# A change to a kernel

A Trainium2 kernel in Tile. Each change is traced through the code before it is run; then its result is given, and at the end why.

## The inputs

From the reference program:

~~~python
kernel_name = 'mk_conv_preact_d2_conv_nchw32_4fd965'
def setup_inputs(seed: int = 0):
    np.random.seed(seed)
    _w = jnp.asarray
    def _rec_inputs():
        import jax
        import jax.numpy as jnp
        _gk = jax.random.key(seed)
        x = -0.00033 + 1 * jax.random.normal(jax.random.fold_in(_gk, 1), (8, 32, 252, 252), jnp.float32)
        return x
    x = _rec_inputs()
    def _L0_conv_setup():
        import jax, jax.numpy as jnp
        import numpy as np
        key = jax.random.key(seed)
        k1, k2 = jax.random.split(key)
        x = jax.random.normal(k1, (8, 32, 252, 252), dtype=jnp.float32)
        weight = jax.random.normal(k2, (32, 32, 5, 5), dtype=jnp.float32)
        return {'x': x, 'weight': weight}
    _L0_conv_all = _L0_conv_setup()
    _L0_conv_in = {k: v for k, v in _L0_conv_all.items() if k in ('weight', )}
    del _L0_conv_all
    def _L1_conv_setup():
        import jax, jax.numpy as jnp
        import numpy as np
        key = jax.random.key(seed)
        k1, k2 = jax.random.split(key)
        x = jax.random.normal(k1, (8, 32, 252, 252), dtype=jnp.float32)
        weight = jax.random.normal(k2, (32, 32, 5, 5), dtype=jnp.float32)
        return {'x': x, 'weight': weight}
    _L1_conv_all = _L1_conv_setup()
    _L1_conv_in = {k: v for k, v in _L1_conv_all.items() if k in ('weight', )}
    del _L1_conv_all
    return {
        "x": x,
        "L0_conv_weight": _L0_conv_in["weight"],
        "L1_conv_weight": _L1_conv_in["weight"],
    }
~~~

## The kernel

This version passes the check below. Lines that stand in the diff are not repeated here, as marked.

~~~python
from contextlib import ExitStack
import concourse.bass as bass
import concourse.tile as tile
from concourse import mybir
from concourse.masks import make_identity
from concourse._compat import with_exitstack
F32 = mybir.dt.float32
BF16 = mybir.dt.bfloat16
# ... lines 9 to 17 stand in the diff
    B, C, H, W = x.shape
    K = w0.shape[1]
    assert (C, K, H, W) == (32, 5, 252, 252)
    NB = H // 2
# ... lines 22 to 28 stand in the diff
    NPIX = NB * NB
    PIECE = 1134
# ... lines 31 to 37 stand in the diff
    vpool = ctx.enter_context(tc.tile_pool(name="vpool", bufs=1))
    cpool = ctx.enter_context(tc.tile_pool(name="cpool", bufs=2))
    wpool = ctx.enter_context(tc.tile_pool(name="wpool", bufs=3))
    opool = ctx.enter_context(tc.tile_pool(name="opool", bufs=2))
# ... lines 42 to 205 stand in the diff
        v.tensor_add(u[:, 1], u[:, 3], g1)
# ... lines 207 to 378 stand in the diff
    import concourse.bacc as _bacc
    import concourse.tile as _tile
    from concourse import mybir as _mybir
    from concourse.bass_utils import run_bass_kernel_spmd as _run
    laid = {
        "x": _np.ascontiguousarray(inputs["x"]),
        "L0_conv_weight": _np.ascontiguousarray(_np.transpose(inputs["L0_conv_weight"], (1, 2, 3, 0))),
        "L1_conv_weight": _np.ascontiguousarray(_np.transpose(inputs["L1_conv_weight"], (1, 2, 3, 0))),
    }
    nc = _bacc.Bacc("TRN2", target_bir_lowering=False, num_devices=1)
    arrays, args = {}, []
    for name, a in laid.items():
        arrays[f"in_{name}_dram"] = a
        args.append(nc.dram_tensor(f"in_{name}_dram", a.shape, _mybir.dt.from_np(a.dtype), kind="ExternalInput").ap())
    for i, (shape, dtype) in enumerate(_OUTS):
        dt = _mybir.dt.from_np(_np.dtype(dtype))
        args.append(nc.dram_tensor(f"out_{i}_dram", shape, dt, kind="ExternalOutput").ap())
    with _tile.TileContext(nc) as tc:
        tile_conv_preact_x2(tc, *args)
    r = _run(nc, [arrays], core_ids=[0])
    got = tuple(r.results[0][f"out_{i}_dram"] for i in range(len(_OUTS)))
    return got[0]
~~~

## The check

Each version is built for the chip and then run in the instruction-level simulator with its race detector on. The run must end, and the outputs must be finite and agree with the reference within bounds. A version can fail by a data race, a semaphore race, a deadlock, NaN or inf, wrong values, a read of memory that it has not written, or a refusal by the build. The simulator fills memory that was never written with NaN and refuses most reads of bytes that still belong to an earlier tile. Tile gives a tile its slot at its first write; tiles of one tag take their slots in the order in which the code first writes them, while other ready work may be reordered; a deadlock over slots is found when the kernel is built.

## Change 1, to the kernel above

~~~diff
--- before.py
+++ after.py
@@ -9,9 +9,11 @@
 AF = mybir.ActivationFunctionType
 ALU = mybir.AluOpType
 AX = mybir.AxisListType
+E = mybir.EngineType
 P = 128
 Q = 32
 EPS = 1e-5
+SLOT = 15.3
 @with_exitstack
 def tile_conv_preact_x2(ctx: ExitStack, tc: tile.TileContext, x: bass.AP, w0: bass.AP, w1: bass.AP, out: bass.AP):
     nc = tc.nc
@@ -22,7 +24,6 @@
     NT = 4
     ROWS = 4 * NT
     NCH = 8
-    HALF = 10
     WIN = (NB + 2, NB + 3)
     WOUT = (NB, NB + 1)
     WMAX = WIN[1]
@@ -31,7 +32,7 @@
     NPIECE = NPIX // PIECE
     NU = 6 * 3 * P
     const = ctx.enter_context(tc.tile_pool(name="const", bufs=1))
-    xpool = ctx.enter_context(tc.tile_pool(name="xpool", bufs=3))
+    xpool = ctx.enter_context(tc.tile_pool(name="xpool", bufs=2))
     spool = ctx.enter_context(tc.tile_pool(name="spool", bufs=2))
     ypool = ctx.enter_context(tc.tile_pool(name="ypool", bufs=9))
     tpool = ctx.enter_context(tc.tile_pool(name="tpool", bufs=5))
@@ -42,164 +43,201 @@
     small = ctx.enter_context(tc.tile_pool(name="small", bufs=2))
     dram = ctx.enter_context(tc.tile_pool(name="dram", bufs=1, space=bass.MemoryType.DRAM))
     psum = ctx.enter_context(tc.tile_pool(name="psum", bufs=4, space=bass.MemoryType.PSUM))
+    V, A, G, T, S = nc.vector, nc.scalar, nc.gpsimd, nc.tensor, nc.sync
+    stt = V.scalar_tensor_tensor
+    table = []
+    def at(t: float, fn, *args, **kw):
+        table.append((t, len(table), fn, args, kw))
     def ps_tile(name: str):
         return psum.tile([P, 2, 512], F32, tag="ps", name=name)
     def quad(cp: int, rp: int) -> slice:
         q = 2 * cp + rp
         return slice(q * Q, (q + 1) * Q)
+    quads = [(cp, rp) for cp in range(2) for rp in range(2)]
     halves = [slice(0, 64), slice(64, 128)]
-    copy = nc.scalar.copy
     def runs(rows):
         got = []
-        for at, r in enumerate(rows):
+        for i, r in enumerate(rows):
             if got and r == got[-1][1] + 2 * got[-1][2]:
                 got[-1][2] += 1
             else:
-                got.append([at, r, 1])
+                got.append([i, r, 1])
         return got
     def image_row(r: int) -> int:
         if r < 0:
             return -r if r == -1 else 0
         return {252: 250, 253: 249, 254: 2, 255: 3, 256: 3}.get(r, r)
-    xs = {}
-    def load(b: int, c: int, h: int):
-        t = xpool.tile([P, HALF, 256], F32, tag="xs", name=f"xs_{b}_{c}_{h}")
-        q0 = c * ROWS + h * 8
-        for cp in range(2):
-            for rp in range(2):
-                rows = [image_row(2 * (q0 + i) - 3 + rp) for i in range(HALF)]
-                for at, r, n in runs(rows):
-                    nc.sync.dma_start(
-                        t[quad(cp, rp), at : at + n, 1 - cp : 1 - cp + W], x[b, :, r : r + 2 * n - 1 : 2, :]
-                    )
-        copy(t[0:64, :, 0:255:254], t[0:64, :, 2:251:248])
-        copy(t[64:128, :, 252:253], t[64:128, :, 250:251])
-        copy(t[64:128, :, 254:255], t[64:128, :, 2:3])
-        xs[b, c, h] = t
-    wraw = []
-    for l, w in enumerate((w0, w1)):
-        t = ypool.tile([P, K, K, C], F32, tag="y", name=f"wraw{l}")
+    xs, xtail = {}, {}
+    def load(b: int, c: int, lo: int, n: int):
+        if lo == ROWS:
+            xtail[b] = small.tile([P, 2, 256], F32, tag="xtail", name=f"xtail_{b}")
+        elif lo == 0:
+            xs[b, c] = xpool.tile([P, ROWS, 256], F32, tag="xs", name=f"xs_{b}_{c}")
+        t = xtail[b] if lo == ROWS else xs[b, c][:, lo : lo + n]
+        q0 = c * ROWS + lo
+        for cp, rp in quads:
+            rows = [image_row(2 * (q0 + i) - 3 + rp) for i in range(n)]
+            for i, r, m in runs(rows):
+                S.dma_start(t[quad(cp, rp), i : i + m, 1 - cp : 1 - cp + W], x[b, :, r : r + 2 * m - 1 : 2, :])
+    def borders(b: int, c: int, lo: int, n: int):
+        t = xtail[b] if lo == ROWS else xs[b, c][:, lo : lo + n]
+        G.tensor_copy(t[0:64, :, 0:255:254], t[0:64, :, 2:251:248])
+        G.tensor_copy(t[64:128, :, 252:253], t[64:128, :, 250:251])
+        G.tensor_copy(t[64:128, :, 254:255], t[64:128, :, 2:3])
+    def parts(b: int, c: int):
+        if (b, c) == (0, 1):
+            return ((0, 2), (2, 6), (8, 8))
+        return ((0, 8), (8, 8)) + (((ROWS, 2),) if c == NCH - 1 else ())
+    ident = const.tile([P, P], F32, tag="ident", name="ident")
+    member = const.tile([P, C // 2], F32, tag="member", name="member")
+    member2 = const.tile([P, C // 2], F32, tag="member2", name="member2")
+    avg = {}
+    coef = const.tile([P, 5], F32, tag="coef", name="coef")
+    eye = const.tile([P, Q], F32, tag="eye", name="eye")
+    resid = const.tile([P, 6, Q], F32, tag="resid", name="resid")
+    def matrices():
+        avg_yy = const.tile([P, 4, C // 2, 2], F32, tag="avg_yy", name="avg_yy")
+        avg_sy = const.tile([P, 4, C // 2, 2], F32, tag="avg_sy", name="avg_sy")
+        avg_ss = const.tile([P, C // 2, 8], F32, tag="avg_ss", name="avg_ss")
+        V.tensor_reduce(member, ident.rearrange("p (g j) -> p g j", j=8), axis=AX.X, op=ALU.add)
         for q in range(4):
-            nc.scalar.dma_start(t[q * Q : (q + 1) * Q], w)
-        wraw.append(t)
-    ident = const.tile([P, P], F32, tag="ident", name="ident")
-    make_identity(nc, ident)
-    member = const.tile([P, C // 2], F32, tag="member", name="member")
-    avg_yy = const.tile([P, 4, C // 2, 2], F32, tag="avg_yy", name="avg_yy")
-    avg_sy = const.tile([P, 4, C // 2, 2], F32, tag="avg_sy", name="avg_sy")
-    avg_ss = const.tile([P, C // 2, 8], F32, tag="avg_ss", name="avg_ss")
-    nc.vector.tensor_reduce(member, ident.rearrange("p (g j) -> p g j", j=8), axis=AX.X, op=ALU.add)
-    for q in range(4):
-        for e in range(2):
-            nc.vector.tensor_scalar(avg_sy[:, q, :, e], member, 1.0 / 8, None, ALU.mult)
-    for j in range(8):
-        nc.vector.tensor_scalar(avg_ss[:, :, j], member, 1.0 / 8, None, ALU.mult)
-    member2 = const.tile([P, C // 2], F32, tag="member2", name="member2")
-    nc.vector.tensor_reduce(
-        member2, ident.rearrange("p (q g e) -> p g q e", q=4, e=2), axis=AX.XY, op=ALU.add
-    )
-    for q in range(4):
-        for e in range(2):
-            nc.vector.tensor_scalar(avg_yy[:, q, :, e], member2, 1.0 / 8, None, ALU.mult)
-    avg_yy = avg_yy.rearrange("p q g e -> p (q g e)")
-    avg_sy = avg_sy.rearrange("p q g e -> p (q g e)")
-    avg_ss = avg_ss.rearrange("p g j -> p (g j)")
-    coef = const.tile([P, 5], F32, tag="coef", name="coef")
-    for i, v in enumerate((1.0, -3.0, 3.0, 6.0, -1.0)):
-        nc.vector.memset(coef[:, i : i + 1], v)
-    def stats_tile(b: int, l: int):
+            for e in range(2):
+                V.tensor_scalar(avg_sy[:, q, :, e], member, 1.0 / 8, None, ALU.mult)
+        for j in range(8):
+            V.tensor_scalar(avg_ss[:, :, j], member, 1.0 / 8, None, ALU.mult)
+        V.tensor_reduce(member2, ident.rearrange("p (q g e) -> p g q e", q=4, e=2), axis=AX.XY, op=ALU.add)
+        for q in range(4):
+            for e in range(2):
+                V.tensor_scalar(avg_yy[:, q, :, e], member2, 1.0 / 8, None, ALU.mult)
+        avg["yy"] = avg_yy.rearrange("p q g e -> p (q g e)")
+        avg["sy"] = avg_sy.rearrange("p q g e -> p (q g e)")
+        avg["ss"] = avg_ss.rearrange("p g j -> p (g j)")
+        for i, v in enumerate((1.0, -3.0, 3.0, 6.0, -1.0)):
+            V.memset(coef[:, i : i + 1], v)
+    GR = ((0.25, -1 / 6, -1 / 6, 1 / 24, 1 / 24, 0.0), (0.0, -1 / 6, 1 / 6, 1 / 12, -1 / 12, 0.0))
+    def residual(eng):
+        V.tensor_reduce(eye, ident.rearrange("p (q o) -> p o q", o=Q), axis=AX.X, op=ALU.add)
+        for cp, rp in quads:
+            for k in range(6):
+                eng.tensor_scalar(resid[quad(cp, rp), k, :], eye[quad(cp, rp), :], GR[1 - rp][k], None, ALU.mult)
+    stats, norm = {}, {}
+    def begin_sums(b: int, l: int):
         n = (NPIECE, NCH)[l]
-        return (
+        stats[b, l] = (
             small.tile([P, 2, n], F32, tag=f"acc{l}", name=f"acc_{b}_{l}"),
             small.tile([P, 1], F32, tag=f"negk{l}", name=f"negk_{b}_{l}"),
         )
-    stats, norm = {}, {}
-    def sums(b: int, l: int, i: int, n: int, src, same, junk):
+    def first_sum(b: int, l: int, i: int, n: int, src, junk, reduce: bool = False):
         if i == 0:
-            stats[b, l] = stats_tile(b, l)
+            begin_sums(b, l)
         acc, negk = stats[b, l]
-        nc.scalar.activation(same, src, AF.Identity, accum_out=acc[:, 0, i : i + 1])
+        if reduce:
+            V.tensor_reduce(acc[:, 0, i : i + 1], src, axis=AX.X, op=ALU.add)
+        else:
+            A.activation(junk, src, AF.Identity, accum_out=acc[:, 0, i : i + 1])
         if i == 0:
-            nc.vector.tensor_scalar(negk, acc[:, 0, 0:1], -1.0 / n, None, ALU.mult)
-        nc.scalar.activation(junk, src, AF.Square, bias=negk, accum_out=acc[:, 1, i : i + 1])
-    def input_stats(b: int, i: int):
+            V.tensor_scalar(negk, acc[:, 0, 0:1], -1.0 / n, None, ALU.mult)
+    def second_sum(b: int, l: int, i: int, src, junk):
+        acc, negk = stats[b, l]
+        A.activation(junk, src, AF.Square, bias=negk, accum_out=acc[:, 1, i : i + 1])
+    pieces = {}
+    def load_piece(b: int, i: int):
         src = x[b].rearrange("ch h w -> (ch h w)").rearrange("(p n) -> p n", p=P)
-        t = spool.tile([P, PIECE], F32, tag="st", name=f"st_{b}_{i}")
-        nc.sync.dma_start(t, src[:, i * PIECE : (i + 1) * PIECE])
-        sums(b, 0, i, PIECE, t, t, t)
-    def finish_stats(b: int, l: int):
+        if b == 0:
+            t = ypool.tile([P, PIECE], F32, tag="y", name=f"st_{b}_{i}")
+        else:
+            t = spool.tile([P, PIECE], F32, tag="st", name=f"st_{b}_{i}")
+        S.dma_start(t, src[:, i * PIECE : (i + 1) * PIECE])
+        pieces[b, i] = t
+    def piece_sums(b: int, i: int, reduce: bool = False):
+        t = pieces.pop((b, i))
+        first_sum(b, 0, i, PIECE, t, t, reduce)
+        second_sum(b, 0, i, t, t)
+    def tiny(name: str, b: int, l: int, n: int = 1):
+        return small.tile([P, n], F32, tag=name, name=f"{name}_{b}_{l}")
+    chain = {}
+    def moments(b: int, l: int):
         acc, negk = stats.pop((b, l))
-        own, other = ((avg_ss, avg_sy), (avg_yy, None))[l]
-        def s(name: str, n: int = 1):
-            return small.tile([P, n], F32, tag=name, name=f"{name}_{b}_{l}")
-        tot = s("tot", 2)
-        nc.vector.tensor_reduce(tot, acc, axis=AX.X, op=ALU.add)
-        mv = s("mv", 2)
-        nc.vector.tensor_scalar(mv, tot, 1.0 / NPIX, None, ALU.mult)
-        dk = s("dk")
-        nc.vector.tensor_add(dk, mv[:, 0:1], negk)
-        nvar = s("nvar")
-        nc.vector.scalar_tensor_tensor(nvar, dk, dk, mv[:, 1:2], ALU.mult, ALU.subtract)
+        tot = tiny("tot", b, l, 2)
+        V.tensor_reduce(tot, acc, axis=AX.X, op=ALU.add)
+        mv = tiny("mv", b, l, 2)
+        V.tensor_scalar(mv, tot, 1.0 / NPIX, None, ALU.mult)
+        dk = tiny("dk", b, l)
+        V.tensor_add(dk, mv[:, 0:1], negk)
+        nvar = tiny("nvar", b, l)
+        stt(nvar, dk, dk, mv[:, 1:2], ALU.mult, ALU.subtract)
+        chain[b, l] = [mv, nvar]
+    def group_mean(b: int, l: int):
+        mv = chain[b, l][0]
         pm = ps_tile(f"pm_{b}_{l}")
-        nc.tensor.matmul(pm[:, 0, 0:1], own, mv[:, 0:1], start=True, stop=True)
-        if other is not None:
-            nc.tensor.matmul(pm[:, 1, 0:1], other, mv[:, 0:1], start=True, stop=True)
-        mean = s("mean", 2)
-        n = 1 if other is None else 2
-        nc.vector.tensor_copy(mean[:, 0:n], pm[:, 0:n, 0])
-        dev = s("dev")
-        nc.vector.tensor_sub(dev, mv[:, 0:1], mean[:, 0:1])
-        sq = s("sq")
-        nc.vector.scalar_tensor_tensor(sq, dev, dev, nvar, ALU.mult, ALU.subtract)
+        T.matmul(pm[:, 0, 0:1], avg[("ss", "yy")[l]], mv[:, 0:1], start=True, stop=True)
+        if l == 0:
+            T.matmul(pm[:, 1, 0:1], avg["sy"], mv[:, 0:1], start=True, stop=True)
+        chain[b, l].append(pm)
+    def deviations(b: int, l: int):
+        mv, nvar, pm = chain[b, l]
+        n = 2 - l
+        mean = tiny("mean", b, l, 2)
+        V.tensor_copy(mean[:, 0:n], pm[:, 0:n, 0])
+        m = tiny(f"means{l}", b, l, 5)
+        V.tensor_scalar(m, coef, mean[:, n - 1 : n], None, ALU.mult)
+        dev = tiny("dev", b, l)
+        V.tensor_sub(dev, mv[:, 0:1], mean[:, 0:1])
+        sq = tiny("sq", b, l)
+        stt(sq, dev, dev, nvar, ALU.mult, ALU.subtract)
+        norm[b, l] = [None, m]
+        chain[b, l] = [sq]
+    def group_var(b: int, l: int):
         pv = ps_tile(f"pv_{b}_{l}")
-        nc.tensor.matmul(pv[:, 0, 0:1], own if other is None else other, sq, start=True, stop=True)
-        var = s("var")
-        nc.vector.tensor_scalar(var, pv[:, 0, 0:1], EPS, None, ALU.add)
-        std = s("std")
-        nc.scalar.activation(std, var, AF.Sqrt)
-        inv = s("inv")
-        nc.vector.reciprocal(inv, std)
-        fix = s("fix")
-        nc.vector.tensor_mul(fix, inv, inv)
-        nc.vector.tensor_mul(fix, fix, var)
-        nc.vector.tensor_scalar(fix, fix, -0.5, 1.5, ALU.mult, ALU.add)
-        rstd = s(f"rstd{l}")
-        nc.vector.tensor_mul(rstd, inv, fix)
-        m = s(f"means{l}", 5)
-        nc.vector.tensor_scalar(m, coef, mean[:, n - 1 : n], None, ALU.mult)
-        norm[b, l] = (rstd, m)
-    eye = const.tile([P, Q], F32, tag="eye", name="eye")
-    nc.vector.tensor_reduce(eye, ident.rearrange("p (q o) -> p o q", o=Q), axis=AX.X, op=ALU.add)
-    G = ((0.25, -1 / 6, -1 / 6, 1 / 24, 1 / 24, 0.0), (0.0, -1 / 6, 1 / 6, 1 / 12, -1 / 12, 0.0))
-    resid = const.tile([P, 6, Q], F32, tag="resid", name="resid")
-    for cp in range(2):
-        for rp in range(2):
-            for k in range(6):
-                nc.vector.tensor_scalar(
-                    resid[quad(cp, rp), k, :], eye[quad(cp, rp), :], G[1 - rp][k], None, ALU.mult
-                )
-    udram = []
-    scaled = {}
-    def transform_weights(l: int):
+        T.matmul(pv[:, 0, 0:1], avg[("sy", "yy")[l]], chain[b, l][0], start=True, stop=True)
+        chain[b, l] = [pv]
+    def variance(b: int, l: int):
+        var = tiny("var", b, l)
+        V.tensor_scalar(var, chain[b, l][0][:, 0, 0:1], EPS, None, ALU.add)
+        std = tiny("std", b, l)
+        A.activation(std, var, AF.Sqrt)
+        chain[b, l] = [var, std]
+    def inverse(b: int, l: int):
+        var, std = chain.pop((b, l))
+        inv = tiny("inv", b, l)
+        V.reciprocal(inv, std)
+        fix = tiny("fix", b, l)
+        V.tensor_mul(fix, inv, inv)
+        V.tensor_mul(fix, fix, var)
+        V.tensor_scalar(fix, fix, -0.5, 1.5, ALU.mult, ALU.add)
+        rstd = tiny(f"rstd{l}", b, l)
+        V.tensor_mul(rstd, inv, fix)
+        norm[b, l][0] = rstd
+    def finish_stats(t: float, b: int, l: int):
+        at(t, moments, b, l)
+        at(t + 0.95, group_mean, b, l)
+        at(t + 1.8, deviations, b, l)
+        at(t + 3.5, group_var, b, l)
+        at(t + 4.6, variance, b, l)
+        at(t + 5.8, inverse, b, l)
+    udram, uraw, wraw, scaled = {}, {}, {}, {}
+    def load_weights(l: int, eng):
+        t = ypool.tile([P, K, K, C], F32, tag="y", name=f"wraw{l}")
+        for q in range(4):
+            eng.dma_start(t[q * Q : (q + 1) * Q], (w0, w1)[l])
+        wraw[l] = t
+    def transform_weights(l: int, v):
         blocks = ypool.tile([P, 3, 3, P], F32, tag="y", name=f"blocks{l}")
-        nc.vector.memset(blocks, 0.0)
-        for cp in range(2):
-            for rp in range(2):
-                for cq in range(2):
-                    for rq in range(2):
-                        rr = [i for i in range(3) if 0 <= 2 * i - rp + rq < K]
-                        cc = [i for i in range(3) if 0 <= 2 * i - cp + cq < K]
-                        a, e = 2 * rr[0] - rp + rq, 2 * cc[0] - cp + cq
-                        n, m = len(rr), len(cc)
-                        at = (2 * cq + rq) * Q
-                        for i in range(n):
-                            nc.vector.tensor_copy(
-                                blocks[quad(cp, rp), rr[0] + i, cc[0] : cc[0] + m, at : at + Q],
-                                wraw[l][quad(cp, rp), a + 2 * i, e : e + 2 * m - 1 : 2, :],
-                            )
-        u = wpool.tile([P, 6, 3, P], F32, tag="u", name=f"u_{l}")
+        v.memset(blocks, 0.0)
+        for cp, rp in quads:
+            for cq, rq in quads:
+                rr = [i for i in range(3) if 0 <= 2 * i - rp + rq < K]
+                cc = [i for i in range(3) if 0 <= 2 * i - cp + cq < K]
+                a, e = 2 * rr[0] - rp + rq, 2 * cc[0] - cp + cq
+                n, m = len(rr), len(cc)
+                to = (2 * cq + rq) * Q
+                for i in range(n):
+                    v.tensor_copy(
+                        blocks[quad(cp, rp), rr[0] + i, cc[0] : cc[0] + m, to : to + Q],
+                        wraw[l][quad(cp, rp), a + 2 * i, e : e + 2 * m - 1 : 2, :],
+                    )
+        u = wpool.tile([P, 6, 3, P], F32, tag="u", name=f"uraw{l}")
         g2, g1, g0 = (blocks[:, i] for i in range(3))
-        v = nc.vector
         v.tensor_scalar(u[:, 0], g0, 0.25, None, ALU.mult)
         v.tensor_copy(u[:, 5], g2)
         v.tensor_add(u[:, 3], g0, g2)
@@ -207,172 +245,251 @@
         v.tensor_scalar(u[:, 1], u[:, 1], -1 / 6, None, ALU.mult)
         v.tensor_sub(u[:, 2], g1, u[:, 3])
         v.tensor_scalar(u[:, 2], u[:, 2], 1 / 6, None, ALU.mult)
-        v.scalar_tensor_tensor(g0, g2, 4.0, g0, ALU.mult, ALU.add)
-        v.scalar_tensor_tensor(u[:, 3], g1, 2.0, g0, ALU.mult, ALU.add)
+        v.tensor_scalar(g2, g2, 4.0, None, ALU.mult)
+        v.tensor_add(g0, g0, g2)
+        v.tensor_scalar(g1, g1, 2.0, None, ALU.mult)
+        v.tensor_add(u[:, 3], g0, g1)
         v.tensor_scalar(u[:, 3], u[:, 3], 1 / 24, None, ALU.mult)
-        v.scalar_tensor_tensor(u[:, 4], g1, -2.0, g0, ALU.mult, ALU.add)
+        v.tensor_sub(u[:, 4], g0, g1)
         v.tensor_scalar(u[:, 4], u[:, 4], 1 / 24, None, ALU.mult)
+        uraw[l] = u
+    def keep_weights(l: int):
         d = dram.tile([P, NU], F32, tag=f"ud{l}", name=f"ud{l}")
-        nc.scalar.dma_start(d, u.rearrange("p k c q -> p (k c q)"))
-        udram.append(d)
-        scaled[0, l] = u
+        A.dma_start(d, uraw[l].rearrange("p k c q -> p (k c q)"))
+        udram[l] = d
     def fetch_weights(b: int, l: int):
         u = wpool.tile([P, 6, 3, P], F32, tag="u", name=f"u_{b}_{l}")
-        nc.sync.dma_start(u.rearrange("p k c q -> p (k c q)"), udram[l])
+        S.dma_start(u.rearrange("p k c q -> p (k c q)"), udram[l])
         scaled[b, l] = u
+    def add_residual(eng, u, ks):
+        for cp, rp in quads:
+            to = (2 * (1 - cp) + (1 - rp)) * Q
+            dst = u[quad(cp, rp), ks, 1 + cp, to : to + Q]
+            eng.tensor_add(dst, dst, resid[quad(cp, rp), ks])
     def scale_weights(b: int, l: int):
-        u = scaled[b, l]
-        flat = u.rearrange("p k c q -> p (k c q)")
-        nc.scalar.activation(flat, flat, AF.Copy, scale=norm[b, l][0])
-        for cp in range(2):
-            for rp in range(2):
-                at = (2 * (1 - cp) + (1 - rp)) * Q
-                dst = u[quad(cp, rp), :, 1 + cp, at : at + Q]
-                nc.gpsimd.tensor_add(dst, dst, resid[quad(cp, rp)])
+        flat = scaled[b, l].rearrange("p k c q -> p (k c q)")
+        A.activation(flat, flat, AF.Copy, scale=norm[b, l][0])
+    def first_weights():
+        u = scaled[0, 0] = wpool.tile([P, 6, 3, P], F32, tag="u", name="u_0_0")
+        for ks in (slice(2, 5, 2), slice(1, 4, 2), slice(0, 6, 5)):
+            V.tensor_scalar(u[:, ks], uraw[0][:, ks], norm[0, 0][0], None, ALU.mult)
+            add_residual(V, u, ks)
     ts = {}
     ytile, ytail = {}, {}
-    def transform(b: int, l: int, c: int):
+    def transform(t0: float, b: int, l: int, c: int, late: float = 0):
         wi = WIN[l]
-        v = vpool.tile([P, ROWS, wi], F32, tag="v", name=f"v_{b}_{l}_{c}")
-        u1 = vpool.tile([P, NT, wi], F32, tag="u1", name=f"u1_{b}_{l}_{c}")
-        u2 = vpool.tile([P, NT, wi], F32, tag="u2", name=f"u2_{b}_{l}_{c}")
-        stt = nc.vector.scalar_tensor_tensor
-        if l == 0:
-            for h in range(2):
-                t = xs.pop((b, c, h))[:, :, 0:256:2]
-                nc.vector.tensor_sub(v[:, 8 * h : 8 * h + 8], t[:, 2:10], t[:, 0:8])
-                for i, u in ((1, u1), (2, u2)):
-                    stt(u[:, 2 * h : 2 * h + 2], t[:, i : i + 5 : 4], -4.0, t[:, i + 2 : i + 7 : 4], ALU.mult, ALU.add)
-        else:
-            t = ytile[b, c]
-            nxt = ytile[b, c + 1] if c + 1 < NCH else ytail[b]
-            nc.vector.tensor_sub(v[:, 0 : ROWS - 2], t[:, 2:ROWS], t[:, 0 : ROWS - 2])
-            nc.vector.tensor_sub(v[:, ROWS - 2 : ROWS], nxt[:, 0:2], t[:, ROWS - 2 : ROWS])
+        got = {}
+        def differences():
+            v = vpool.tile([P, ROWS, wi], F32, tag="v", name=f"v_{b}_{l}_{c}")
+            u1 = vpool.tile([P, NT, wi], F32, tag="u1", name=f"u1_{b}_{l}_{c}")
+            u2 = vpool.tile([P, NT, wi], F32, tag="u2", name=f"u2_{b}_{l}_{c}")
+            if l == 0:
+                t = xs.pop((b, c))[:, :, 0:256:2]
+                nxt = (xs[b, c + 1] if c + 1 < NCH else xtail[b])[:, :, 0:256:2]
+            else:
+                t = ytile[b, c]
+                nxt = ytile[b, c + 1] if c + 1 < NCH else ytail[b]
+            V.tensor_sub(v[:, 0 : ROWS - 2], t[:, 2:ROWS], t[:, 0 : ROWS - 2])
             stt(u1, t[:, 1:ROWS:4], -4.0, t[:, 3:ROWS:4], ALU.mult, ALU.add)
             stt(u2[:, 0 : NT - 1], t[:, 2 : ROWS - 4 : 4], -4.0, t[:, 4:ROWS:4], ALU.mult, ALU.add)
+            V.tensor_sub(v[:, ROWS - 2 : ROWS], nxt[:, 0:2], t[:, ROWS - 2 : ROWS])
             stt(u2[:, NT - 1], t[:, ROWS - 2], -4.0, nxt[:, 0], ALU.mult, ALU.add)
-        t24 = tpool.tile([P, 2, NT, wi], F32, tag="t", name=f"t24_{b}_{l}_{c}")
-        t13 = tpool.tile([P, 2, NT, wi], F32, tag="t", name=f"t13_{b}_{l}_{c}")
-        t05 = tpool.tile([P, NT, 2, wi], F32, tag="t", name=f"t05_{b}_{l}_{c}")
-        vt = v.rearrange("p (t i) w -> p t i w", i=4)
-        nc.vector.tensor_sub(t24[:, 0], u2, u1)
-        stt(t24[:, 1], vt[:, :, 1], -2.0, vt[:, :, 2], ALU.mult, ALU.add)
-        stt(t13[:, 0], u2, norm[b, l][1][:, 3:4], u1, ALU.add, ALU.add)
-        stt(t13[:, 1], vt[:, :, 1], 2.0, vt[:, :, 2], ALU.mult, ALU.add)
-        stt(t05, vt[:, :, 0:2], -4.0, vt[:, :, 2:4], ALU.mult, ALU.add)
-        ts[b, l, c] = (t24, t13, t05)
-    def conv(b: int, l: int, c: int):
+            got.update(v=v.rearrange("p (t i) w -> p t i w", i=4), u1=u1, u2=u2)
+        def points24():
+            t = tpool.tile([P, 2, NT, wi], F32, tag="t", name=f"t24_{b}_{l}_{c}")
+            V.tensor_sub(t[:, 0], got["u2"], got["u1"])
+            stt(t[:, 1], got["v"][:, :, 1], -2.0, got["v"][:, :, 2], ALU.mult, ALU.add)
+            ts[b, l, c] = {0: t}
+        def points13():
+            t = tpool.tile([P, 2, NT, wi], F32, tag="t", name=f"t13_{b}_{l}_{c}")
+            stt(t[:, 0], got["u2"], norm[b, l][1][:, 3:4], got["u1"], ALU.add, ALU.add)
+            stt(t[:, 1], got["v"][:, :, 1], 2.0, got["v"][:, :, 2], ALU.mult, ALU.add)
+            ts[b, l, c][1] = t
+        def points05():
+            t = tpool.tile([P, NT, 2, wi], F32, tag="t", name=f"t05_{b}_{l}_{c}")
+            stt(t, got["v"][:, :, 0:2], -4.0, got["v"][:, :, 2:4], ALU.mult, ALU.add)
+            ts[b, l, c][2] = t
+        at(t0, differences)
+        at(t0 + 3.6, points24)
+        at(t0 + 4.9 + late, points13)
+        at(t0 + 6.2, points05)
+    def conv(t0: float, b: int, l: int, c: int, nth: int):
         wo = WOUT[l]
         n = NT * wo
-        t24, t13, t05 = ts.pop((b, l, c))
-        u = scaled[b, l]
-        m = norm[b, l][1]
-        stt = nc.vector.scalar_tensor_tensor
-        def products(ks, rhs, name):
-            ps = ps_tile(f"{name}_{b}_{l}_{c}")
-            for e, k in enumerate(ks):
-                dst = ps[:, e, 0:n].rearrange("p (t w) -> p t w", t=NT)
-                for i in range(3):
-                    nc.tensor.matmul(
-                        dst, u[:, k, 2 - i, :], rhs[e][:, :, i : i + wo], start=(i == 0), stop=(i == 2)
-                    )
-            return ps
-        y = ypool.tile([P, ROWS, (WMAX, wo)[l]], F32, tag="y", name=f"y_{b}_{l}_{c}")
-        cols = slice(1, 1 + wo) if l == 0 else slice(0, wo)
-        def yrow(i: int):
-            return y[:, i:ROWS:4, cols]
+        got = {}
+        def product(k: int):
+            which, e = {2: (0, 0), 4: (0, 1), 1: (1, 0), 3: (1, 1), 0: (2, 0), 5: (2, 1)}[k]
+            if e == 0:
+                got[which] = ps_tile(f"m{which}_{b}_{l}_{c}")
+            ps, u, t = got[which], scaled[b, l], ts[b, l, c][which]
+            rhs = t[:, :, e] if which == 2 else t[:, e]
+            dst = ps[:, e, 0:n].rearrange("p (t w) -> p t w", t=NT)
+            for i in range(3):
+                T.matmul(dst, u[:, k, 2 - i, :], rhs[:, :, i : i + wo], start=(i == 0), stop=(i == 2))
         def rows(a):
             return a.rearrange("p (t w) -> p t w", t=NT)
-        ps24 = products((2, 4), (t24[:, 0], t24[:, 1]), "m24")
-        d = cpool.tile([P, 2, n], F32, tag="d", name=f"d_{b}_{l}_{c}")
-        nc.scalar.activation(d[:, 0], ps24[:, 0, 0:n], AF.Identity, bias=m[:, 1:2])
-        nc.scalar.activation(d[:, 1], ps24[:, 1, 0:n], AF.Identity, bias=m[:, 0:1])
-        ps13 = products((1, 3), (t13[:, 0], t13[:, 1]), "m13")
-        s = vpool.tile([P, 2, n], F32, tag="s", name=f"s_{b}_{l}_{c}")
-        nc.vector.tensor_add(s, ps13[:, :, 0:n], d)
-        nc.vector.tensor_sub(d, ps13[:, :, 0:n], d)
-        stt(yrow(1), rows(d[:, 1]), 2.0, rows(d[:, 0]), ALU.mult, ALU.add)
-        stt(yrow(2), rows(s[:, 1]), 4.0, rows(s[:, 0]), ALU.mult, ALU.add)
-        nc.vector.tensor_add(s[:, 0], s[:, 0], s[:, 1])
-        stt(d[:, 0], d[:, 1], 8.0, d[:, 0], ALU.mult, ALU.add)
-        ps05 = products((0, 5), (t05[:, :, 0], t05[:, :, 1]), "m05")
-        stt(yrow(0), rows(ps05[:, 0, 0:n]), m[:, 2:3], rows(s[:, 0]), ALU.add, ALU.add)
-        stt(yrow(3), rows(ps05[:, 1, 0:n]), m[:, 3:4], rows(d[:, 0]), ALU.add, ALU.add)
-        if l == 0:
-            keep(b, c, y)
-        else:
-            store(b, c, y)
-    def keep(b: int, c: int, y):
-        ytile[b, c] = y
+        def yrow(i: int):
+            cols = slice(1, 1 + wo) if l == 0 else slice(0, wo)
+            return got["y"][:, i:ROWS:4, cols]
+        def evacuate(e: int):
+            if e == 0:
+                got["d"] = cpool.tile([P, 2, n], F32, tag="d", name=f"d_{b}_{l}_{c}")
+            m = norm[b, l][1]
+            A.activation(got["d"][:, e], got[0][:, e, 0:n], AF.Identity, bias=m[:, (1, 0)[e] : (2, 1)[e]])
+        def sums():
+            got["s"] = vpool.tile([P, 2, n], F32, tag="s", name=f"s_{b}_{l}_{c}")
+            V.tensor_add(got["s"], got[1][:, :, 0:n], got["d"])
+        def differences():
+            V.tensor_sub(got["d"], got[1][:, :, 0:n], got["d"])
+        def middle():
+            s, d = got["s"], got["d"]
+            got["y"] = ypool.tile([P, ROWS, (WMAX, wo)[l]], F32, tag="y", name=f"y_{b}_{l}_{c}")
+            if l == 0:
+                ytile[b, c] = got["y"]
+            stt(yrow(1), rows(d[:, 1]), 2.0, rows(d[:, 0]), ALU.mult, ALU.add)
+            stt(yrow(2), rows(s[:, 1]), 4.0, rows(s[:, 0]), ALU.mult, ALU.add)
+            V.tensor_add(s[:, 0], s[:, 0], s[:, 1])
+            stt(d[:, 0], d[:, 1], 8.0, d[:, 0], ALU.mult, ALU.add)
+        def outer():
+            m = norm[b, l][1]
+            stt(yrow(0), rows(got[2][:, 0, 0:n]), m[:, 2:3], rows(got["s"][:, 0]), ALU.add, ALU.add)
+            stt(yrow(3), rows(got[2][:, 1, 0:n]), m[:, 3:4], rows(got["d"][:, 0]), ALU.add, ALU.add)
+        for i, k in enumerate((2, 4, 1, 3, 0, 5)):
+            at(t0 + 2.55 * i, product, k)
+        at(t0 + 3.5, evacuate, 0)
+        at(t0 + 6.2, evacuate, 1)
+        at(t0 + 10.2, sums)
+        at(t0 + 11.4, differences)
+        at(t0 + 12.6, middle)
+        at(t0 + SLOT, outer)
+        (keep if l == 0 else store)(t0 + SLOT + 1.5, b, c, got)
+    def keep(t0: float, b: int, c: int, got):
         lo, hi = (1 if c == 0 else 0), (ROWS - 1 if c == NCH - 1 else ROWS)
-        inner = y[:, lo:hi, 1 : 1 + NB]
-        junk = vpool.tile([P, ROWS, NB], BF16, tag="junk", name=f"junk_{b}_{c}")
-        sums(b, 1, c, (hi - lo) * NB, inner, junk[:, lo:hi], junk[:, lo:hi])
-        copy(y[:, :, 0:1], y[:, :, 1:2])
-        copy(y[0:64, :, NB + 1 : NB + 2], y[0:64, :, NB : NB + 1])
-        copy(y[64:128, :, NB + 1 : NB + 2], y[64:128, :, NB - 1 : NB])
-        copy(y[:, :, NB + 2 : NB + 3], y[:, :, 2:3])
-        if c == 0:
-            copy(y[:, 0, :], y[:, 1, :])
-            t = small.tile([P, 2, WMAX], F32, tag="ytail", name=f"ytail_{b}")
-            copy(t, y[:, 2:4, :])
-            ytail[b] = t
-        if c == NCH - 1:
-            for cp in range(2):
-                copy(y[quad(cp, 0), ROWS - 1, :], y[quad(cp, 0), ROWS - 2, :])
-                copy(y[quad(cp, 1), ROWS - 1, :], y[quad(cp, 1), ROWS - 3, :])
-    def store(b: int, c: int, y):
-        for h in range(2):
-            o = opool.tile([P, 4, 2 * WOUT[1]], F32, tag="o", name=f"o_{b}_{c}_{h}")
+        def stat(which: int):
+            src = got["y"][:, lo:hi, 1 : 1 + NB]
+            if which == 0:
+                got["junk"] = vpool.tile([P, ROWS, NB], BF16, tag="junk", name=f"junk_{b}_{c}")
+                first_sum(b, 1, c, (hi - lo) * NB, src, got["junk"][:, lo:hi])
+            else:
+                second_sum(b, 1, c, src, got["junk"][:, lo:hi])
+        def reflect():
+            y, copy = got["y"], A.copy
+            copy(y[:, :, 0:1], y[:, :, 1:2])
+            copy(y[0:64, :, NB + 1 : NB + 2], y[0:64, :, NB : NB + 1])
+            copy(y[64:128, :, NB + 1 : NB + 2], y[64:128, :, NB - 1 : NB])
+            copy(y[:, :, NB + 2 : NB + 3], y[:, :, 2:3])
+            if c == 0:
+                copy(y[:, 0, :], y[:, 1, :])
+                t = ytail[b] = small.tile([P, 2, WMAX], F32, tag="ytail", name=f"ytail_{b}")
+                copy(t, y[:, 2:4, :])
+            if c == NCH - 1:
+                for cp in range(2):
+                    copy(y[quad(cp, 0), ROWS - 1, :], y[quad(cp, 0), ROWS - 2, :])
+                    copy(y[quad(cp, 1), ROWS - 1, :], y[quad(cp, 1), ROWS - 3, :])
+        at(t0, stat, 0)
+        at(t0 + 2.7, stat, 1)
+        at(t0 + 5.5, reflect)
+    def store(t0: float, b: int, c: int, got):
+        def interleave(h: int):
+            o = got["o", h] = opool.tile([P, 4, 2 * WOUT[1]], F32, tag="o", name=f"o_{b}_{c}_{h}")
             for s in range(2):
                 for cp in range(2):
-                    copy(o[halves[s], :, cp::2], y[halves[cp], 8 * h + 4 * s : 8 * h + 4 * s + 4, :])
+                    A.copy(o[halves[s], :, cp::2], got["y"][halves[cp], 8 * h + 4 * s : 8 * h + 4 * s + 4, :])
+        def send(h: int):
+            o = got.pop(("o", h))
             for s in range(2):
                 for rp in range(2):
                     r = 2 * (c * ROWS + 8 * h + 4 * s) - 1 + rp
                     use = [i for i in range(4) if 0 <= r + 2 * i < H]
                     if not use:
                         continue
-                    i, n = use[0], len(use)
+                    i, m = use[0], len(use)
                     q = 2 * s + rp
-                    nc.scalar.dma_start(
-                        out[b, :, r + 2 * i : r + 2 * i + 2 * n - 1 : 2, :],
-                        o[q * Q : (q + 1) * Q, i : i + n, 1 : 1 + W],
+                    S.dma_start(
+                        out[b, :, r + 2 * i : r + 2 * i + 2 * m - 1 : 2, :], o[q * Q : (q + 1) * Q, i : i + m, 1 : 1 + W]
                     )
+        at(t0, interleave, 0)
+        at(t0 + 2.7, send, 0)
+        at(t0 + 5.0, interleave, 1)
+        at(t0 + 7.7, send, 1)
     order = []
     for k in range(B * NCH + NCH):
         if k < B * NCH:
             order.append((k // NCH, 0, k % NCH))
         if k >= NCH:
             order.append((k // NCH - 1, 1, k % NCH))
-    firsts = [n for n in order if n[1] == 0]
-    def prepare(b: int, l: int, c: int):
-        if c == 0:
-            finish_stats(b, l)
-            if b:
-                fetch_weights(b, l)
-            scale_weights(b, l)
-        transform(b, l, c)
-        if l == 0:
-            i = firsts.index((b, l, c))
-            if i + 1 < len(firsts):
-                nb, _, ncx = firsts[i + 1]
-                for h in range(2):
-                    load(nb, ncx, h)
-            if b + 1 < B and c < 7:
+    slot = {n: i for i, n in enumerate(order)}
+    inputs = [(b, c) for b in range(B) for c in range(NCH)]
+    t0 = -100.0
+    at(t0, load_weights, 0, A)
+    for i in range(6):
+        at(t0, load_piece, 0, i)
+    at(t0, make_identity, nc, ident)
+    at(t0 + 0.5, matrices)
+    at(t0 + 1, piece_sums, 0, 0)
+    at(t0 + 2, transform_weights, 0, V)
+    for i in range(1, 4):
+        at(t0 + 2 * i + 5, piece_sums, 0, i)
+        at(t0 + 2 * i + 5.5, load_piece, 0, i + 5)
+    for i in range(4, NPIECE):
+        at(t0 + 2 * i + 5, piece_sums, 0, i, True)
+        if i + 5 < NPIECE:
+            at(t0 + 2 * i + 5.5, load_piece, 0, i + 5)
+    t0 = -60.0
+    at(t0, residual, G)
+    for i in range(2):
+        for part in parts(*inputs[i]):
+            at(t0 + i, load, *inputs[i], *part)
+            at(t0 + i + 0.5, borders, *inputs[i], *part)
+    at(t0 + 2, load_weights, 1, S)
+    t0 = -20.0
+    finish_stats(t0, 0, 0)
+    at(t0 + 8, first_weights)
+    transform(t0 + 10, *order[0])
+    for part in parts(*inputs[2]):
+        at(t0 + 14, load, *inputs[2], *part)
+        at(t0 + 21, borders, *inputs[2], *part)
+    at(t0 + 10, keep_weights, 0)
+    at(t0 + 11, transform_weights, 1, G)
+    at(t0 + 12, keep_weights, 1)
+    for i, (b, l, c) in enumerate(order):
+        t0 = i * SLOT
+        conv(t0, b, l, c, i)
+        if i + 1 < len(order):
+            transform(t0 + 1.6, *order[i + 1], late=2.5 if order[i + 1] in ((0, 1, 0), (B - 1, 1, 0)) else 0)
+            nb, nl, ncx = order[i + 1]
+            k = inputs.index((nb, ncx)) + 2
+            if nl == 0 and k < len(inputs):
+                for part in parts(*inputs[k]):
+                    at(t0 + 4.0, load, *inputs[k], *part)
+                    at(t0 + 15.5, borders, *inputs[k], *part)
+        if l == 0 and b + 1 < B:
+            wide = 1 if b == 0 else 2
+            if c == 0:
+                at(t0 + 1.0, load_piece, b + 1, 0)
+                at(t0 + 1.0, load_piece, b + 1, 1)
+            if c < NPIECE // 2:
                 for j in range(2):
-                    input_stats(b + 1, 2 * c + j)
-    for i in range(NPIECE):
-        input_stats(0, i)
-    for h in range(2):
-        load(0, 0, h)
-    transform_weights(0)
-    transform_weights(1)
-    prepare(*order[0])
-    for i, n in enumerate(order):
-        if i + 1 < len(order):
-            prepare(*order[i + 1])
-        conv(*n)
+                    p = 2 * c + j
+                    t = t0 + (j * SLOT if wide == 2 else 2.7 * j) + 9.0
+                    at(t, piece_sums, b + 1, p)
+                    if p + 2 < NPIECE:
+                        at(t + 2.6, load_piece, b + 1, p + 2)
+            if c == 2:
+                at(t0 + 14, fetch_weights, b + 1, 0)
+            if c == NCH - 1:
+                finish_stats(t0 + 1.6, b + 1, 0)
+                at(t0 + 8.2, scale_weights, b + 1, 0)
+                at(t0 + 10.4, lambda b=b: add_residual(G, scaled[b + 1, 0], slice(0, 6)))
+        if l == 0 and c == NCH - 1:
+            t0 += SLOT
+            at(t0 + 0.3, fetch_weights, b, 1)
+            finish_stats(t0 + 6.4, b, 1)
+            at(t0 + 13.2, scale_weights, b, 1)
+            at(t0 + 15.25, lambda b=b: add_residual(G, scaled[b, 1], slice(0, 6)))
+    with tc.manual_schedule(engines={E.PE, E.DVE, E.Activation, E.Pool, E.SP}):
+        for _, _, fn, args, kw in sorted(table, key=lambda e: e[:2]):
+            fn(*args, **kw)
 _OUTS = [((8, 32, 252, 252), "float32")]
 def kernel(**inputs):
     import numpy as _np
~~~

### Trace

1. Hunks in order.
- Header: adds `E` and `SLOT`.
- `HALF` goes. `xpool` goes from 3 bufs of [P,10,256] to 2 of [P,ROWS,256].
- Body: work is deferred through `at(t, fn, ...)`. There is a new `xtail` tag in `small`. Borders move to Pool. The batch-0 pieces and `wraw`/`blocks` use `ypool` tag "y". Statistics are split into stages. Weights are split into `uraw` and `u_0_0`.
- Weight algebra: the fused ops become in-place scale plus add.
- Transform and conv are staged over tags v, u1, u2, t, d, s, y, ps, o. Output DMAs move to SP.
- The tail fills the table and emits it sorted by time inside `tc.manual_schedule`.

2. Space. Does it fit in SBUF? Bytes per partition, padded to 32:
- const: 512+64+64+3·512+32+128+768 = 3104.
- xpool 2·16384 = 32768; spool 2·4544 = 9088; ypool 9·8256 = 74304; tpool 5·4128 = 20640.
- vpool 8256+2080+2080+4064+4032 = 20512; cpool 8128; wpool 27648; opool 8128.
- small: 128+64+64+11·32+64+64+1056+2048 = 3840, twice = 7680.
- Sum 212000. The Trainium skill (SBUF page) gives about 208 KiB usable. It fits with about 800 bytes left, which is thin. PSUM is 4 tiles of two banks, all eight.

3. Input rows. Part (16,2) of c=7 has q0=128, so rows 253, 255 (rp 0) and 254, 256 (rp 1) map to 249, 3 and 2, 3. These are the old tile's rows 8 and 9. Columns: cp 0 loads 1..252 and cp 1 loads 0..251. Borders fill 0 and 254, and 252 and 254. The read `0:256:2` takes 0..254, so every byte has a writer.

4. xs order. Is `nxt` written before it is read? Batch 0: chunks 0 and 1 load at -60 and -59. `differences` of chunk 0 runs at -10. Chunk 2 loads at -6 into chunk 0's slot, with borders at 1.0. Chunk 1's `differences` at 1.6 reads it. Chunk 3 loads at 4.0, with borders at 15.5, before 16.9. In general chunk k is loaded after `differences` of k-2, so two slots suffice. Both `xs.pop` and `borders` find their keys. `xtail` is made with chunk 7, before its only reader.

5. Input arithmetic. u1 takes t[1,5,9,13] and t[3,7,11,15]. u2 takes t[2,6,10] with t[4,8,12], then t[14] with nxt[0]. v[14:16] takes nxt[0:2]. These are the old values.

6. Weights. `u[:, 5]`, `u[:, 1]` and `u[:, 2]` are made before `g2` and `g1` are scaled in place. Then g0+4·g2 plus or minus 2·g1 gives u3 and u4, unchanged algebra. Pool gets only memset, copy, add, sub and immediate scaling, all on SBUF. `first_weights` covers k = 2,4 / 1,3 / 0,5, once each, and leaves `uraw[0]` intact for the later `keep_weights(0)`.

7. wpool, 3 slots. The first three are uraw0 (-98), u_0_0 (-12), uraw1 (-9). Both kept copies are issued by -8. `fetch_weights(1,0)` comes at 2S+14, when uraw0 is dead. `fetch_weights(0,1)` at 8S+0.3 follows u_0_0's last matmul at 7S+12.75. Steady state holds u_b_0, u_(b-1)_1 and u_(b+1)_0. u_b_1 follows u_b_0's last product. No holder has a later reader.

8. ypool, 9 slots. Could a new y wait on a later instruction? The prologue holds wraw0, six pieces and blocks0 = 8. Piece 6 is loaded after pieces 0 and 1 are consumed. Pieces 6..13 come from i=1..8, so all 14 exist. At 8S+12.6: y_0_1..7 plus y_1_0 = 8, since y_0_0 was last read at 8S+1.6. At 9S+12.6 the layer-1 y makes 9. That one is read for the last time at 10S+6.5, before y_1_1 at 10S+12.6. For (b-1,1,c) the count is at most (7-c)+(c+1)+1 = 9. It closes exactly at the limit.

9. Other slots.
- t: the current t24 ends at 2.55 and t13 at 7.65. The next three are written at 5.2, 6.5 and 7.8, so at most 4 of 5 live. With `late`, t13 comes at 9.0, still fine.
- v/u1/u2 are read by 9.0 and rewritten at 16.9.
- s spans 10.2 to 15.3, next at 25.5. junk spans 16.8 to 19.5, next at 32.1.
- d has two slots.
- spool: piece p is consumed before p+2 is loaded.
- o: each send precedes the tile two later.
- ytail_b is read during (b+1,0,7), with only ytail_(b+1) beside it.

10. PSUM. m0 is live 0 to 6.2, m1 5.1 to 11.4, m2 10.2 to 15.3. pm/pv add one: pv of layer 1 at 9.9 to 11.0 meets m1 and m2, giving 3 of 4. Each k has its own bank, so `start` clears nothing belonging to its partner. Index map (2,4), (1,3), (0,5) with biases m[1], m[0] matches the old code. n ≤ 508 fits a bank.

11. Statistics. Is `norm` present when a stage fetches it?
- (0,0): deviations at -18.2, inverse -14.2, first_weights -12.
- (1,0): deviations at 7S+3.4, points13 at 7S+6.5. Inverse 7S+7.4, scale 8.2, residual 10.4, conv at 8S.
- (0,1): last second sum at 8S+4.2, moments 8S+6.4, deviations 8.2, late points13 9.0. Inverse 12.2, scale 13.2, residual 15.25, conv at 15.3.
- (7,1): the same offsets, with `late`.
- Other batches have two more slots. The last piece for b≥1 falls in the slot before c=7, and `means`/`rstd` need only two generations.
- The matrices match: ss and sy from mv, then sy for the variance of l=0; yy for both of l=1.

12. Emission order elsewhere. Stats start at S+1.5 after `outer` at S. `reflect` of y_0_7 at 8S+7.0 precedes its layer-1 readers. The V-to-G-to-A waits in the prologue (`keep_weights(1)` behind Pool's transform) all point to earlier entries, so no cycle forms. Cross-engine and DMA dependencies, the moved output DMAs included, remain ordinary tile accesses and carry Tile's waits. What is printed does not say how `manual_schedule` behaves; nothing printed conflicts with it.

13. Weighing. No missing writer, wrong index or slot cycle turned up. The riskiest new accesses are the `nxt` read of xs, closed by borders at 15.5 before 16.9, and the ninth y slot, closed by `at(t0 + 5.0, interleave, 1)` before the next `middle`. What remains is the thin space margin and the builder's treatment of the manual order. The forecast is a pass.

Verdict before the run: it passes the check (chance of passing: 82 in 100).

### Result

The version passed the check. It also gave the right result on a Trainium2 chip.

## Why change 1 passed

A near version read memory that it had not written, or went out of bounds:

~~~text
RuntimeError: Attempt to read data for sbuf tensor xs_0_2_444 (id: 57) accessed memory that's potentially conflicting with
  - xs_0_0_282 (line 77, id: 34)
~~~

From that version to this one (the hunks that bear on the fault; 5 others are left out):

~~~diff
--- before.py
+++ after.py
@@ -450,7 +447,7 @@
     at(t0 + 8, first_weights)
     transform(t0 + 10, *order[0])
-    for h in range(2):
-        at(t0 + 14, load, *inputs[2], h)
-        at(t0 + 25, borders, *inputs[2], h)
+    for part in parts(*inputs[2]):
+        at(t0 + 14, load, *inputs[2], *part)
+        at(t0 + 21, borders, *inputs[2], *part)
     at(t0 + 10, keep_weights, 0)
     at(t0 + 11, transform_weights, 1, G)
~~~

The easiest place to break is chunk 1's read of its neighbour. `differences` for (0,0,1) runs at 1.6 and reads `nxt[:, 0:2]` of `xs[0, 2]` through `[:, :, 0:256:2]`, columns 0 to 254. The DMAs fill only 1..252 on partitions 0..63 and 0..251 on 64..127. Columns 0 and 254 of the lower half, and 252 and 254 of the upper, come only from `borders`. With `xpool` at two bufs, `xs_0_2` sits where `xs_0_0` was. Here `at(t0 + 21, borders, *inputs[2], *part)` gives 1.0, before 1.6.

In the near version `at(t0 + 25, borders, *inputs[2], h)` gave 5.0. The read was emitted first, so no dependency on the copies could exist, and the border columns still belonged to the old tile. The message names exactly `xs_0_2` against `xs_0_0`. It does not name the reading instruction; that it is this `differences` is likely, and the code shows no other read before 5.0 of those columns.

The deciding rule is stated with the check: the simulator refuses most reads of bytes that still belong to an earlier tile. That the near version's copies were emitted after the read follows from the code's sorted table. Chunks loaded in the loop are safe in the version that passed: chunk 3's borders at 15.5 precede the next slot's read at 16.9. The near version's loop is not printed.

The trace in hindsight. Step 4 decided it: it set borders at 1.0 against the read at 1.6, and step 13 named the same kind of access, though with the loop's times, 15.5 and 16.9, and not the tighter prologue pair. One step is false in a number. Step 11 says "Other batches have two more slots". For b from 1 to 6, `order` runs (b,0,7), (b-1,1,7), (b+1,0,0), (b,1,0), so the transform of (b,1,0) comes one slot later than in the `late` cases; layer 0 also gains one, from b = 2 on. The conclusion stands. The pass settles the thin margin of step 2, the full ninth y slot of step 8, and the doubt in steps 12 and 13 about `manual_schedule`, which rested on unprinted builder behaviour. The chip gave the right result as well.

To carry over. When a hand-timed emission table splits a tile's fill into DMA loads and later border copies, compare the time of every fill part with the earliest reader, including a neighbour chunk's read, and work out the prologue's times separately from the loop's.
